# A change to a kernel

A Trainium2 kernel in Tile. Each change is traced through the code before it is run; then its result is given, and at the end why.

## The inputs

From the reference program:

~~~python
kernel_name = 'mk_gnn_resnorm_d1_gnn_r8_82d4e1'
~~~

The reference program's inputs, by name, type and shape:

~~~text
x: float32 [12500, 128]
src: int32 [200000]
dst: int32 [200000]
edge_attr_42: float32 [200000, 42]
edge_weight: float32 [200000]
node_vec: float32 [12500]
L0_gnn_w_rel1: float32 [10, 128, 128]
L0_gnn_root1: float32 [128, 128]
L0_gnn_b1: float32 [128]
L0_gnn_w_rel2: float32 [10, 128, 128]
L0_gnn_root2: float32 [128, 128]
L0_gnn_b2: float32 [128]
~~~

## The kernel

This version passes the check below. Parts that the changes do not touch are left out, as marked.

~~~python
from contextlib import ExitStack
import concourse.bass as bass
import concourse.tile as tile
from concourse import bass_isa, mybir
from concourse.bass import ds
from concourse.masks import make_identity
from concourse._compat import with_exitstack
F32 = mybir.dt.float32
BF16 = mybir.dt.bfloat16
I32 = mybir.dt.int32
AF = mybir.ActivationFunctionType
ALU = mybir.AluOpType
AX = mybir.AxisListType
PSUM = bass.MemoryType.PSUM
DRAM = bass.MemoryType.DRAM
DVE = mybir.EngineType.DVE
SP = mybir.EngineType.SP
P = 128
NREL = 10
EMB = 16
RS = 32
# ... lines 22 to 27 stand in the diff
OB = 7
GQ = 8
GB2 = 8
AHEAD = 1
BEHIND = 2
LAND = 2
DB = 8
Q = 32
L = 40
CT = 128
YB = 512
RN = 2 * YB
RT = 11
REACH = 560
SIGMAS = 4.25
BN = 2 * P
KSEEN = (3, 43)
KGAP = 44
HB = 4
SPLIT = 64
LEAD = 40
LAST = 40
READY = 5
NEAR = 4
GAPW = 112
LOW = 1 << 13
TOPN = (1 << 14) - 1
OFF = 80
EDGE = 2 * OFF + WN
RW = RN + EDGE
W = 128
GT = 125
EPS = 1e-5
FAR = 1 << 20
@with_exitstack
def rgcn_resnorm_kernel(ctx: ExitStack, tc: tile.TileContext, x, src, dst, attr, w_rel1, root1, b1,
                        w_rel2, root2, b2, out):
    nc = tc.nc
    N, C = x.shape
    E = src.shape[0]
    D = attr.shape[1]
    CE = CT * P
    NT = -(-E // P)
    NCH = -(-NT // CT)
    parts = [(t, min(QB, NT - t)) for t in range(0, NT, QB)]
    NPT = len(parts)
    CP = CT // QB
    NPAD = N + W
    starts = list(range(0, N - YB - 2 * P, BN))
# ... lines 77 to 96 left out
    def finished_in(k):
        return -(-done_after(k) // QB) - 1 + BEHIND
    K0, K1 = KSEEN
    seen_from = {k: QB * (finished_in(k) + READY) for k in range(K0, K1 + 1)}
    NR = min(P - 1, 1 + (NT - seen_from[K0]) // RT)
    T0 = NT - RT * NR
    NX = T0 + RT
    ER = RT * P
# ... lines 105 to 107 left out
        return starts[max((k for k in seen_from if seen_from[k] <= t), default=K0) + 1] if t >= NX else starts[KGAP + 1]
    dense = [1 - limit_of(t) / N for t in range(T0, NT)]
    mean = [sum(P * d for d in dense[r * RT:(r + 1) * RT]) for r in range(NR)]
    var = [sum(P * d * (1 - d) for d in dense[r * RT:(r + 1) * RT]) for r in range(NR)]
    cap_of = [min(ER, int(m + SIGMAS * v ** 0.5) + 1) for m, v in zip(mean, var)]
    def extents(a, b, base):
        to, at = [], base
        for r in range(a, b):
            m, d = sum(mean[a:r]), (SIGMAS ** 2 * sum(var[a:r])) ** 0.5
            e, g = sum(mean[a:r + 1]), (SIGMAS ** 2 * sum(var[a:r + 1])) ** 0.5
            to.append((max(base, int(base + m - d) - 1), int(base + e + g) + 3))
        return to
    def row_width(r):
        return int(max(11.6 / dense[t] for t in range(r * RT, r * RT + RT)) + 1.99) if r else GAPW
    def rows_at(u, at):
        rs = [r for r, (lo, hi) in at.items() if lo < u * P + P and hi > u * P]
        return (min(rs), max(rs)) if rs else (max(at), max(at))
    def nodes_at(u, at):
        a, b = rows_at(u, at)
        return STEP * (T0 + RT * a) - OFF, min(N - 1, STEP * (T0 + RT * (b + 1)) + OFF + WN)
    sections, slots, extent = [], 0, [{}, {}]
    for l, (a, last) in enumerate(((0, SPLIT), (SPLIT, NR))):
        while a < last:
            b = a + 1
            while b < last:
                at = dict(enumerate(extents(a, b + 1, 0), a))
                ns = [nodes_at(u, at) for u in range(-(-at[b][1] // P))]
                if max(hi - lo for lo, hi in ns) + row_width(b) > REACH:
                    break
                b += 1
            sections.append((a, slots))
            extent[l].update(enumerate(extents(a, b, slots), a))
            slots = extent[l][b - 1][1]
            a = b
        slots = -(-slots // P) * P
        if not l:
            UX = slots // P
    NT2 = slots // P
    def floor_of(t):
        return starts[sum(done_after(k) <= t for k in range(NBLK - 1))]
    def bounds(t):
        return max(0, t * STEP - OFF, floor_of(t)), min(N - 1, t * STEP + OFF)
    def bounds2(u):
        return nodes_at(u, extent[u >= UX])
    def width2(u):
        a, b = rows_at(u, extent[u >= UX])
# ... lines 154 to 159 stand in the diff
    small = ctx.enter_context(tc.tile_pool(name="small", bufs=2))
    ps_f = ctx.enter_context(tc.tile_pool(name="ps_f", bufs=2, space=PSUM))
    hD = dram.tile([N, C], F32, name="hD")
    hT = dram.tile([C, N], F32, name="hT")
    XH = dram.tile([2 * N, 2 * C], F32, name="XH")
    YD = dram.tile([(N + 1) * NREL, C], F32, name="YD")
    by_node = YD.rearrange("(n r) c -> n (r c)", r=NREL)
    SD = dram.tile([C, NREL, N], F32, name="SD")
    KD = dram.tile([1, L + NT * P + L], F32, name="KD")
    CN = dram.tile([1, NT * P], F32, name="CN")
    counts = dram.tile([RS, NPAD], F32, name="counts")
    fast = ctx.enter_context(ExitStack())
    keep = fast.enter_context(tc.tile_pool(name="keep", bufs=1))
    rows_ = fast.enter_context(tc.tile_pool(name="rows", bufs=2))
    lasting = fast.enter_context(tc.tile_pool(name="lasting", bufs=1))
    gathers = [lasting.tile([P, GQ * C], F32, name=f"g{i}") for i in range(GB)]
    hots_ = [lasting.tile([P, YB], F32, name=f"oh{i}") for i in range(OB)]
    staged = [lasting.tile([P, HB * C], F32, name=f"ys{i}") for i in range(2)]
    turn_of_ = {"g": 0, "oh": 0, "ys": 0}
    def next_of(kind, of):
        turn_of_[kind] += 1
        return of[(turn_of_[kind] - 1) % len(of)]
    first_layer = ExitStack()
    ps_z = first_layer.enter_context(tc.tile_pool(name="ps_z", bufs=1, space=PSUM))
    ps_c = first_layer.enter_context(tc.tile_pool(name="ps_c", bufs=1, space=PSUM))
    prep = first_layer.enter_context(tc.tile_pool(name="prep", bufs=1))
    eqp = first_layer.enter_context(tc.tile_pool(name="eqp", bufs=2))
    ident = const.tile([P, P], F32, name="ident")
    make_identity(nc, ident)
    idxE = keep.tile([P, NT], I32, name="idxE")
    keyE = keep.tile([P, NT], F32, name="keyE")
    wE = keep.tile([P, NT], F32, name="wE")
    moved = keep.tile([P, 2 * G], I32, name="moved")
    movedf = keep.tile([P, 2 * G], F32, name="movedf")
    cc = keep.tile([P, 2, NREL, RW], F32, name="cc")
    def chunk_rows(c):
        return min(CT, NT - c * CT)
    def rows_from(to, a, c, left, n):
        p = chunk_rows(c)
        last = c == NCH - 1
        full = p - 1 if last else p
        nc.sync.dma_start(to[:full, :n], bass.AP(a.tensor, a.offset + c * CE - left, [[P, full], [1, n]]))
        if last:
            m = n
            nc.sync.dma_start(to[full:p, :m], bass.AP(a.tensor, a.offset + E - P - left, [[P, 1], [1, m]]))
    behind = mybir.DependencyInfo(mybir.DependencyClass.NoSync, mybir.DependencyReason.SCHED_ONLY)
# ... lines 206 to 215 left out
    def turned(t, c, shift=0):
# ... lines 217 to 219 left out
        pt = ps_f.tile([P, YB], F32, name="pf")
        nc.tensor.transpose(pt[:, :p], t[:p], ident[:p, :p])
        return pt, t0, p
    def to_edges(to, at, c):
        pt, t0, p = at
        return early(c, nc.vector.tensor_copy(to[:, t0:t0 + p], pt[:, :p]))
    def sources_in(c):
        p = chunk_rows(c)
        s_i = prep.tile([P, P], I32, name="s_i")
# ... lines 229 to 243 left out
    pads = const.tile([P, L + 1], I32, name="pads")
# ... lines 245 to 254 left out
    nc.gpsimd.iota(low, pattern=[[0, 1]], base=16 * (STEP * T0 - OFF), channel_multiplier=16 * STEP * RT,
# ... lines 256 to 258 left out
    bank = ps_c.tile([P, YB], F32, name="bank")
    at = [0]
    def in_bank(n):
        at[0] += n
        assert at[0] <= YB
# ... lines 264 to 268 left out
    nc.vector.tensor_copy(identb, ident)
# ... lines 270 to 282 left out
    flag_i = const.tile([1, 1], I32, name="flag_i")
    b_i = keep.tile([NCH, CT], I32, name="b_i")
    b_r = keep.tile([NCH, CT], I32, name="b_r")
# ... lines 286 to 290 left out
    def places():
# ... lines 292 to 303 left out
        early(0, nc.vector.tensor_scalar(lows, lows, float(P), None, op0=ALU.mult))
# ... lines 305 to 313 left out
        lap_of = keep.tile([NCH, CT], I32, name="lap_of")
# ... lines 315 to 321 left out
        nc.vector.tensor_reduce(worst, off, axis=AX.X, op=ALU.max)
        nc.vector.tensor_tensor(fl[:NCH], fl[:NCH], worst, op=ALU.max)
    limit = keep.tile([P, RT], F32, name="limit")
    rooms = keep.tile([P, 2], F32, name="rooms")
    some = keep.tile([P, 1], F32, name="some")
    def more(to, r, by):
        nc.vector.tensor_scalar(some, place, r - 0.5, float(by), op0=ALU.is_gt, op1=ALU.mult)
        nc.vector.tensor_tensor(to, to, some, op=ALU.add)
    def row_limits():
        tiles = keep.tile([P, RT], F32, name="tiles")
        nc.vector.tensor_scalar(some, place, float(RT), float(T0), op0=ALU.mult, op1=ALU.add)
        nc.vector.tensor_scalar(tiles, columns[:, :RT], some, None, op0=ALU.add)
        nc.vector.memset(limit, 0.0)
        yield 1
        for k, t in seen_from.items():
            if k > K0:
                nc.vector.scalar_tensor_tensor(limit, tiles, t - 0.5, limit, op0=ALU.is_gt, op1=ALU.add)
            if k % 4 == 0:
                yield 1
        nc.vector.tensor_scalar(limit, limit, float(BN), float(starts[K0 + 1]), op0=ALU.mult, op1=ALU.add)
        nc.vector.memset(limit[:1], float(limit_of(T0)))
        yield 1
        nc.vector.tensor_scalar(tiles, limit, -P / N, float(P), op0=ALU.mult, op1=ALU.add)
        nc.vector.tensor_reduce(rooms[:, 0:1], tiles, axis=AX.X, op=ALU.add)
        nc.vector.tensor_tensor(tiles, tiles, tiles, op=ALU.mult)
        nc.vector.tensor_reduce(rooms[:, 1:2], tiles, axis=AX.X, op=ALU.add)
        nc.vector.scalar_tensor_tensor(rooms[:, 1:2], rooms[:, 1:2], -1 / P, rooms[:, 0:1], op0=ALU.mult, op1=ALU.add)
        nc.vector.tensor_scalar(rooms[:, 1:2], rooms[:, 1:2], SIGMAS ** 2, None, op0=ALU.mult)
        yield 1
# ... lines 351 to 353 left out
    def by_relation(a, b, limit=None):
        m, f = moved[:, :b - a], movedf[:, :b - a]
        idx, key = idxE[:, a:b], keyE[:, a:b]
        nc.vector.tensor_scalar(f, key, 0.0, float(KW - 1), op0=ALU.max, op1=ALU.min)
        nc.vector.tensor_scalar(m, f, 171.0, None, op0=ALU.mult)
        nc.vector.tensor_scalar(m, m, 11, None, op0=ALU.arith_shift_right)
        nc.vector.scalar_tensor_tensor(key, m, -float(WN), key, op0=ALU.mult, op1=ALU.add)
        nc.vector.scalar_tensor_tensor(m, idx, float(NREL), m, op0=ALU.mult, op1=ALU.add)
# ... lines 362 to 366 left out
    NC2 = -(-NT2 // P)
# ... lines 368 to 370 left out
    def tile_limits():
# ... lines 372 to 374 left out
        low_of = [-(-extent[r >= SPLIT][r][1] // P) for r in range(NR - 1)]
        low_of[SPLIT - 1] = UX
        high_of = [extent[r >= SPLIT][r][0] // P for r in range(1, NR)]
        for to, first in zip(reach_of, (low_of, high_of)):
            nc.vector.memset(to, 0.0)
            for i, t in enumerate(first):
                nc.vector.scalar_tensor_tensor(to, u, t - 0.5, to, op0=ALU.is_gt, op1=ALU.add)
                if i % 8 == 7:
                    yield 1
        nc.vector.memset(first_of, 0.0)
        was = 0
        for r, to in sections[1:]:
            more(first_of, r, to - was)
            was = to
        nc.vector.tensor_scalar(high, low, -1.0, float(16 * TOPN + 15), op0=ALU.mult, op1=ALU.add)
        a, b = reach_of
        nc.vector.tensor_scalar(a, a, -float(STEP * RT), float(TOPN - (STEP * T0 - OFF)), op0=ALU.mult, op1=ALU.add)
        nc.vector.tensor_scalar(b, b, float(STEP * RT), float(STEP * (T0 + RT) + OFF + WN), op0=ALU.mult, op1=ALU.add)
        nc.vector.tensor_scalar(b, b, float(N - 1), -1.0, op0=ALU.min, op1=ALU.mult)
        nc.vector.tensor_scalar(b, b, float(TOPN), None, op0=ALU.add)
        yield 1
    wsb, rsb, bsb = [], [], []
    def weights_in():
        for l, (wr, ro, bi) in enumerate(((w_rel1, root1, b1), (w_rel2, root2, b2))):
            t = const.tile([P, NREL, C], F32, name=f"w{l}")
            later(nc.sync.dma_start(t, wr.rearrange("r d o -> d r o")))
            wsb.append(t)
            t = const.tile([P, C], F32, name=f"root{l}")
            later(nc.sync.dma_start(t, ro))
            rsb.append(t)
            t = const.tile([P, 1], F32, name=f"b{l}")
            later(nc.sync.dma_start(t, bi.rearrange("(c o) -> c o", o=1)))
            bsb.append(t)
    def argmax(c, ty, v, p, n, pool, ri, top):
        early(c, nc.vector.tensor_reduce(top[:p], v, axis=AX.X, op=ALU.max))
        eq = pool.tile([P, n, NREL], F32, name="eq")
        nc.vector.tensor_tensor(eq[:p], v, top[:p, :, None].to_broadcast([p, n, NREL]), op=ALU.is_equal)
        nc.vector.tensor_tensor(eq[:p], eq[:p], ri[:p, None, :].to_broadcast([p, n, NREL]), op=ALU.mult)
        nc.vector.tensor_reduce(top[:p], eq[:p], axis=AX.X, op=ALU.max)
# ... lines 414 to 424 left out
    def types_in(c):
        p = chunk_rows(c)
        last = c == NCH - 1
        d_i = prep.tile([P, P + L + 1], I32, name="d_i")
# ... lines 429 to 436 left out
    def types_part(c, got, q):
# ... lines 438 to 440 left out
        if q + 2 < P // Q:
            got[2].append(attributes_in(c, q + 2))
    def types_out(c, got):
# ... lines 444 to 446 left out
        d_i, ty, _ = got
# ... lines 448 to 456 left out
    def keys_turned(c, got, d_f):
        p = chunk_rows(c)
        key = prep.tile([P, P], F32, name="key")
        nc.vector.tensor_scalar(key[:p], d_f[:p, :P], d_f[:p, 0:1], None, op0=ALU.subtract)
        nc.vector.scalar_tensor_tensor(key[:p], got[1][:p], float(WN), key[:p], op0=ALU.mult, op1=ALU.add)
        return turned(key, c)
    def checked(c, d_f):
# ... lines 464 to 470 left out
        nc.vector.tensor_reduce(f[:p, 0:1], bad[:p], axis=AX.X, op=ALU.max)
        nc.vector.tensor_tensor(f[:p, 1:2], d_f[:p, P - 1:P], d_f[:p, 0:1], op=ALU.subtract)
        nc.vector.tensor_scalar(f[:p, 1:2], f[:p, 1:2], float(WN) - 0.5, None, op0=ALU.is_gt)
        nc.vector.tensor_reduce(f[:p, 0:1], f[:p], axis=AX.X, op=ALU.max)
# ... lines 475 to 479 left out
    def keys_in(c):
# ... lines 481 to 483 left out
        if c == 0:
            ahead.append(d)
# ... lines 486 to 488 left out
    def same(c, kh, d):
# ... lines 490 to 495 left out
        nc.vector.tensor_tensor(eq[:p], kpP[:p, None, :R].to_broadcast([p, DB, R]), fore, op=ALU.is_equal)
        return eq
    def summed_up(c, eq, d, pc):
        p = window_of(c)[1]
        R = P + L
        if d == 1:
            pc = ps_f.tile([P, 4, P], F32, name="pf")
# ... lines 503 to 507 left out
    def weights_turned(c, held):
# ... lines 509 to 512 left out
        nc.vector.tensor_reduce(cn[:p], pc[:p].rearrange("p k e -> p e k"), axis=AX.X, op=ALU.add)
# ... lines 514 to 524 left out
    def prepared(c):
        got = types_in(c)
        s_i = sources_in(c + 1) if c + 1 < NCH else None
        yield 2
# ... lines 529 to 531 left out
        yield 1
        types_part(c, got, 1)
        yield LAND - 1
        if s_i is not None:
            to_edges(idxE, at, c + 1)
        yield 1
        types_part(c, got, 2)
        yield 1
        types_part(c, got, 3)
        yield 1
        d_f = types_out(c, got)
        at = keys_turned(c, got, d_f)
        yield 1
        checked(c, d_f)
        kh = keys_in(c)
        yield LAND - 1
        to_edges(keyE, at, c)
        pc = eq = None
        yield 1
        for d in range(1, L + 1, DB):
            eq = same(c, kh, d)
            yield 1
            pc = summed_up(c, eq, d, pc)
            yield 1
        yield LAND - 1
        held = [pc]
        del pc
        at = weights_turned(c, held)
        yield LAND
# ... lines 561 to 564 left out
    def rows_dma(sb, dr, k, store):
        n0, n, _ = block(k)
        full = n // P
        pairs = []
        if full:
            pairs.append((sb[:, :full], dr[n0:n0 + full * P, :].rearrange("(t p) c -> p t c", p=P)))
        if n % P:
            pairs.append((sb[:n % P, full], dr[n0 + full * P:n0 + n, :]))
        for a, b in pairs:
            nc.sync.dma_start(b, a) if store else nc.sync.dma_start(a, b)
    zero = const.tile([P, YB], F32, name="zero")
# ... lines 576 to 588 left out
    def features_in(k, l, xb):
# ... lines 590 to 595 left out
        pt = ps_f.tile([P, YB], F32, name="pf")
        for t, h in subs:
            nc.tensor.transpose(pt[:, t * P:t * P + h], xb[:h, t, :], ident[:h, :h])
        nc.scalar.activation(fT[:, :n], pt[:, :n], AF.Copy)
        return fT
    def summed(fT, k, l):
        n0, n, subs = block(k)
        po = ps_f.tile([P, YB], F32, name="pf")
        nc.tensor.matmul(po[:, :n], rsb[l], fT[:, :n], start=True, stop=False)
        nc.tensor.matmul(po[:, :n], ident, acc[:, n0:n0 + n], start=False, stop=True)
# ... lines 606 to 612 left out
    def block_rows(a, k, l):
        n0, n, subs = block(k)
        pr = ps_f.tile([P, 4, C], F32, name="pf")
        for t, h in subs:
            nc.tensor.transpose(pr[:h, t, :], a[:, t * P:t * P + h], ident)
# ... lines 618 to 627 left out
    def normed(k, xb, pr, held=None):
# ... lines 629 to 631 left out
        _, n, subs = block(k)
# ... lines 633 to 646 left out
    HELD = "clamped to a node on the chip"
    def cleared(l, k, h):
        n0, n, _ = block(k)
        o = n0 % RN
        H = NREL // 2
        nc.scalar.activation(cc[:, l, h * H:(h + 1) * H, o:o + n], zero[:, None, :n].to_broadcast([P, H, n]), AF.Copy)
    def sums_stored(k):
        n0, n, _ = block(k)
# ... lines 655 to 665 left out
    def projected(k, l, sums, w=None, f=None, po=None):
        n = block(k)[1]
        if po is None:
            po = ps_f.tile([P, YB], F32, name="pf")
# ... lines 670 to 674 left out
    def gathered(g, j, table, idx, n):
        nc.gpsimd.indirect_dma_start(out=g[:, j * C:(j + n) * C], out_offset=None, in_=table,
                                     in_offset=bass.IndirectOffsetOnAxis(ap=idx, axis=0))
    def hots(keys, weights, cols, n, m):
        oh = next_of("oh", hots_)
        for j in range(n):
            nc.vector.tensor_scalar(oh[:, j * m:(j + 1) * m], cols[:, :m], keys[:, j:j + 1], weights[:, j:j + 1],
                                    op0=ALU.is_equal, op1=ALU.mult)
        return oh
    def offsets(row, t0, n, limits, ring=True):
        lims = [limits(t0 + j) for j in range(n)]
        if ring:
            laps = [lap_of_tile(t0 + j) * RN for j in range(n)]
            lims = [(lo - a, hi - a) for (lo, hi), a in zip(lims, laps)]
            assert all(hi + WN <= RW for _, hi in lims)
        vals = nc.values_load_multi_w_load_instructions(
            row, engines=[DVE], min_val=min(a for a, _ in lims), max_val=max(b for _, b in lims),
            skip_runtime_bounds_check_because="clamped to these nodes on the chip")[1]
        return [nc.s_assert_within(v, a, b, skip_runtime_bounds_check_because="clamped to these nodes on the chip")
                for v, (a, b) in zip(vals, lims)]
    def sum_into(ls, zp, at, off, w):
        m = NREL * w
        if ls.stop - ls.start == 2:
            s = cc[:, :, :, ds(off, w)]
            z = zp[:, at:at + 2 * m].rearrange("c (l r n) -> c l r n", r=NREL, n=w)
        else:
            s = cc[:, ls.start, :, ds(off, w)]
            z = zp[:, at:at + m].rearrange("c (r n) -> c r n", n=w)
        nc.vector.tensor_tensor(s, s, z, op=ALU.add)
    class Later:
        def __init__(self):
            self.due = []
        def at(self, t, f):
            self.due.append((t, f))
        def run(self, t):
            while True:
# ... lines 711 to 724 left out
    def table_rows(a):
        n = min(2 * YB, N - a)
        h = n // P * P
        nc.scalar.dma_start(XH[a:a + n, :C], x[a:a + n, :])
        if h:
            nc.scalar.dma_start(XH[a:a + h, C:].rearrange("(t p) c -> p t c", p=P),
                                zero[:, None, :C].to_broadcast([P, h // P, C]))
        if n - h:
            nc.scalar.dma_start(XH[a + h:a + n, C:], zero[:n - h, :C])
    def layer_1():
# ... lines 735 to 738 left out
        def finish(k, t):
# ... lines 740 to 744 left out
            u = QB if t < NT else 0
# ... lines 746 to 752 left out
            def projected_rows(b, h, r):
                kept_rows()
                m = min(HB, NREL - r) * C
                yb = yb_ if u else next_of("zp", fixed)
                nc.tensor.matmul(yb[:h, :m], fin_a[k][:, b * P:b * P + h], wsb[1][:, r:r + m // C, :], start=True, stop=True)
                unkept.append(lambda: projected_kept(yb, b, h, r))
# ... lines 759 to 766 left out
            def rows_out(_):
                a = fin_a[k]
                pr = ps_f.tile([P, 4, C], F32, name="pf")
                n0, n, subs = block(k)
                for i, h in subs:
                    nc.tensor.transpose(pr[:h, i, :], a[:, i * P:i * P + h], ident)
                po.append(pr)
            def rows_kept(_):
# ... lines 775 to 779 left out
            def features_kept(_):
                n0, n, _ = block(k)
# ... lines 782 to 789 left out
            for j, (b, h, r) in enumerate(groups):
                i = 2 + j if k <= K1 else 1 + j
                todo.at(t + i * u, lambda _, b=b, h=h, r=r: projected_rows(b, h, r))
# ... lines 793 to 796 left out
            if both:
                todo.at(t + u, lambda _: sums_stored(k))
# ... lines 799 to 805 left out
            if k + 1 < NBLK - 1:
                def fetch(t):
                    xbs[k + 1] = rows_in(k + 1)
                def turn(t):
                    n0, n, subs = block(k + 1)
                    pt = ps_f.tile([P, YB], F32, name="pf")
                    for i, h in subs:
                        nc.tensor.transpose(pt[:, i * P:i * P + h], xbs[k + 1][:h, i, :], ident[:h, :h])
                    po.append(pt)
# ... lines 815 to 824 left out
        def kept_rows(_=None):
# ... lines 826 to 828 left out
        yb_ = ps_z.tile([P, YB], F32, name="yb")
# ... lines 830 to 832 left out
        for c in range(1, NCH):
            jobs.job(max(0, (c - 1) * CP - 3) * QB, prepared(c), QB)
        jobs.job(80 * QB, tile_limits(), 2 * QB)
        jobs.job(180 * QB, row_limits(), 2 * QB)
        for n, a in enumerate(range(0, N, 2 * YB)):
            jobs.at((1 + n * 5 // 2) * QB, lambda t, a=a: table_rows(a))
        jobs.at(0, lambda t: nc.scalar.dma_start(YD[:NREL], zero[:NREL, :C]))
        cuts = sorted({NX, NT, *(t for t in seen_from.values() if t > NX)})
        for a, b in zip(cuts, cuts[1:]):
            for m in range(a, b, G):
                jobs.at(max(0, a // QB - 14) * QB, lambda t, m=m, e=min(b, m + G): shifted_rows(m, e, limit_of(m)))
        jobs.at(90 * QB, lambda t: by_relation(T0, NX, limit_of(T0)))
        for n, a in enumerate(range(0, T0, 2 * G)):
            jobs.at((92 + 2 * n) * QB, lambda t, a=a: by_relation(a, min(T0, a + 2 * G)))
        for i, a in enumerate(range(0, NREL * RW, YB)):
            def wipe(t, a=a):
                m = min(YB, NREL * RW - a)
                nc.scalar.activation(cc[:, 1].rearrange("p r n -> p (r n)")[:, a:a + m], zero[:, :m], AF.Copy)
            jobs.at((2 + i) * QB, wipe)
        used = {}
        turn_of_["zp"] = 0
        fixed = [ps_z.tile([P, YB], F32, name=f"zp{i}") for i in range(4)]
        for p in range(-AHEAD, NPT + BEHIND):
# ... lines 856 to 860 left out
            t = p * QB
            if p < NPT:
# ... lines 863 to 868 left out
                slot = [p % 2 * QB + j if plain else 2 * (QB - 1 - j if turn else j) for j in range(n)]
# ... lines 870 to 880 left out
            def products(g, oh, slot, a, b):
                n = parts[p][1]
                for j in range(a, min(b, n)):
                    i = parts[p][0] + j
                    if j % 2 == 0:
                        zps[p, j // 2] = next_of("zp", fixed)
                    zp, o = zps[p, j // 2], j % 2 * 2 * KW
                    for l in (0, 1) if i >= NX else (0,):
                        nc.tensor.matmul(zp[:, o + l * KW:o + (l + 1) * KW], g[:, (slot[j] + l) * C:(slot[j] + l + 1) * C],
                                         oh[:, j * KW:(j + 1) * KW], start=True, stop=True)
            def sums(a, b, then=None):
# ... lines 892 to 896 left out
                if not a and t0 % CT == 0:
                    row = rows_.tile([1, CT], I32, name="row")
# ... lines 899 to 902 left out
                for j in range(a, min(b, n)):
                    i = t0 + j
                    if i and lap_of_tile(i) > lap_of_tile(i - 1):
                        ls = ALL if i >= NX else ONE
                        lap_begun(ls)
                        if lap_of_tile(i) * RN < lap:
                            todo.at(t + 3 * QB, lambda _, ls=ls: edge_cleared(ls))
# ... lines 910 to 912 left out
                if b < QB:
# ... lines 914 to 916 left out
                while done < NBLK and t0 + n >= done_after(done):
                    finish(done, t)
                    done += 1
            if p < NPT - 1:
                sums(0, 2)
                products(*made, 0, 2)
                todo.run(t - QB // 2)
                jobs.run(t)
                sums(2, QB)
                products(*made, 2, QB)
            else:
# ... lines 928 to 931 left out
                sums(2, QB, p < NPT and (lambda: products(*made, 2, QB)))
# ... lines 933 to 941 left out
    for a in range(0, NREL * RW, YB):
        m = min(NREL * RW - a, YB)
# ... lines 944 to 961 left out
    comp = fast.enter_context(tc.tile_pool(name="comp", bufs=1))
    home[0] = comp
    ps_y = fast.enter_context(tc.tile_pool(name="ps_y", bufs=1, space=PSUM))
    banks = [ps_y.tile([P, YB], F32, name=f"zy{i}") for i in range(3)]
    turn_of_["zp"] = 0
    masking = ExitStack()
    ps_m = masking.enter_context(tc.tile_pool(name="ps_m", bufs=1, space=PSUM))
    idxB = comp.tile([P, NT2], I32, name="idxB")
    keyB = comp.tile([P, NT2], F32, name="keyB")
    wB = comp.tile([P, NT2], F32, name="wB")
    rowB = comp.tile([1, NT2], I32, name="rowB")
    mask = ps_m.tile([P, 3 * YB], I32, name="go")
# ... lines 974 to 978 left out
    packed = comp.tile([P, -(-NT2 // P), 2 * P], F32, name="packed")
    edge = STEP * (T0 + RT * SPLIT)
    def brought_together(ready, first):
        EW = P + ER
        spans_ = {}
        at = 0
        for name, m in (("A", EW), ("X", EW), ("Y", EW), ("K", ER), ("S", ER), ("V", ER)):
            spans_[name] = flat[:NR, at:at + m]
            at += m
        A, X, Y, K, S, V = (spans_[n] for n in "AXYKSV")
        Z = comp.tile([P, P], F32, name="Z")[:NR]
        Si = S.bitcast(I32)
# ... lines 991 to 994 left out
        real = E - (NT - RT) * P
        nc.vector.memset(Si[:, real:], -1)
        for to, a, o in ((Si, src, 0), (A[:, P:], CN, 0), (K, KD, L)):
            whole = NR - 1 if to is Si else NR
            for r, n in ((0, NR // 16 * 16), (NR // 16 * 16, whole - NR // 16 * 16)):
                nc.sync.dma_start(to[r:r + n], bass.AP(a.tensor, a.offset + o + (T0 + r * RT) * P, [[ER, n], [1, ER]]))
            if whole < NR:
                nc.sync.dma_start(to[whole:NR, :real], bass.AP(a.tensor, a.offset + o + (NT - RT) * P, [[ER, 1], [1, real]]))
        tri = comp.tile([P, P], F32, name="tri")
        assert at <= FIRST - 4 * BN
        yield 1
# ... lines 1006 to 1008 left out
        for r, _ in sections[1:]:
            nc.vector.memset(tri[:r, r:], 0.0)
        yield 1
        nc.scalar.activation(A[:, :P], zero[:NR, :P], AF.Copy)
        nc.scalar.activation(X[:, :P], zero[:NR, :P], AF.Copy)
        nc.scalar.activation(Y[:, :P], zero[:NR, :P], AF.Copy)
        none = iotaM[:NR, 0:1].to_broadcast([NR, ER])
        lims = mask[:NR, :RT].bitcast(F32)
        nc.vector.tensor_copy(lims, limit[:NR])
        shaped = [a.rearrange("r (t e) -> r t e", e=P) for a in (skip, V, Si)]
        lims = lims[:, :, None].to_broadcast([NR, RT, P])
        nc.vector.tensor_tensor(shaped[0], shaped[2], lims, op=ALU.is_lt)
        for a in range(0, RT, 4):
            pt = ps_f.tile([P, YB], F32, name="pf")
            n = min(RT - a, 4)
# ... lines 1024 to 1029 left out
        yield 1
        before = mask[:NR, :ER].bitcast(F32)
        for j in range(RT):
            for a in range(0, ER, YB):
                lo, hi = max(a, j * P), min(a + YB, ER)
# ... lines 1035 to 1037 left out
            if j in (1, 4):
                yield 1
        nc.vector.scalar_tensor_tensor(A[:, P:], Si, 128.0, A[:, P:], op0=ALU.mult, op1=ALU.add)
        nc.vector.scalar_tensor_tensor(K, K, low[:NR], none, op0=ALU.subtract, op1=ALU.max)
        f = comp.tile([P, 4], F32, name="fB")
# ... lines 1043 to 1048 left out
        po = ps_f.tile([P, YB], F32, name="pf")
        nc.tensor.matmul(po[:NR, :3], tri[:NR, :NR], f[:NR, :3], start=True, stop=True)
        nc.vector.scalar_tensor_tensor(before, before, float(LOW), K, op0=ALU.mult, op1=ALU.add)
        yield 1
# ... lines 1053 to 1056 left out
        start = comp.tile([P, 4], I32, name="start")
# ... lines 1058 to 1062 left out
        d0, d1 = X.bitcast(I32), Y.bitcast(I32)
        nc.vector.scalar_tensor_tensor(d0[:, P:], before, f[:NR, 2:3], V, op0=ALU.add, op1=ALU.mult)
        yield 1
        go, gl = mask[:NR, :EW - KW], Z.bitcast(I32)
        assert 64 < KW < P
        for s in range(11):
# ... lines 1069 to 1078 left out
            yield 1
            c = max(m, KW)
            for to, a in ((d1, d0), (A, A)):
                if near:
                    nc.vector.copy_predicated(to[:, l - m:KW - m], gl[:, l:KW], a[:, l:KW])
                nc.vector.copy_predicated(to[:, c - m:EW - m], go[:, c - KW:], a[:, c:])
            d0, d1 = d1, d0
            yield 1
# ... lines 1087 to 1097 left out
        yield 1
        n = -(-NT2 // P)
        assert sorted(first) == list(range(n))
        hots = [t[:, :EW].rearrange("r (c t) -> r c t", t=P) for t in (X, Y)]
        both = bass.AP(A.tensor, A.offset, [A.ap[0], [far, 2], [1, EW]])
        def put(i, c):
            u0, u1 = c * P, min(NT2, c * P + P) - 1
            p = u1 + 1 - u0
            m = max(-(-(P - 1 + cap_of[r]) // P) for r in range(rows_at(u0, extent[u0 >= UX])[0], rows_at(u1, extent[u1 >= UX])[1] + 1))
            assert m * P <= EW
            o = i * (EW // P)
            assert o + EW // P <= EW - KW
            qc = mask[:, o:o + EW // P].bitcast(F32)
            nc.vector.tensor_scalar(qc[:NR, :m], columns[:NR, :m], f[:NR, 3:4], -float(u0), op0=ALU.add, op1=ALU.add)
            hot = hots[i % 2]
            nc.vector.tensor_tensor(hot[:, :m], columns[:NR, None, :].to_broadcast([NR, m, P]),
                                    qc[:NR, :m, None].to_broadcast([NR, m, P]), op=ALU.is_equal)
            pp = ps_f.tile([P, YB], F32, name="pf")
            for j in range(m):
                nc.tensor.matmul(pp[:p, :2 * P], hot[:, j, :p], both[:, :, j * P:(j + 1) * P], start=(j == 0), stop=(j == m - 1))
            nc.scalar.activation(packed[:p, c], pp[:p, :2 * P], AF.Copy)
        put(0, first[0])
        yield 1
        head = listed(first[0])
        for i, c in enumerate(first[1:]):
            put(i + 1, c)
            next(head, None)
            yield 1
        for _ in head:
            yield 1
        ready.add(first[0])
        for c in first[1:]:
            yield from listed(c)
            ready.add(c)
    def listed(c):
        u0 = c * P
        p = min(P, NT2 - u0)
        la, lk = packed[:, c, :P], packed[:, c, P:]
        li = comp.tile([P, P], I32, name="li")
        s_f = comp.tile([P, P], F32, name="bs_f")
        nc.vector.tensor_copy(li[:p], la[:p])
        si = comp.tile([P, P], I32, name="si")
        ki = comp.tile([P, P], I32, name="ki")
        dn = comp.tile([P, P], F32, name="dn")
        nc.vector.tensor_scalar(si[:p], li[:p], 7, None, op0=ALU.arith_shift_right)
        nc.vector.tensor_scalar(s_f[:p], si[:p], float(N - 1), float(NREL), op0=ALU.min, op1=ALU.mult)
        nc.vector.tensor_copy(ki[:p], lk[:p])
        nc.vector.tensor_scalar(si[:p], ki[:p], 15, None, op0=ALU.bitwise_and)
        nc.vector.tensor_tensor(s_f[:p], s_f[:p], si[:p], op=ALU.subtract)
        nc.vector.tensor_scalar(s_f[:p], s_f[:p], NREL + 15.0, NREL * N + NREL - 1.0, op0=ALU.add, op1=ALU.min)
        ps = ps_f.tile([P, YB], F32, name="pf")
# ... lines 1149 to 1155 stand in the diff
                if vals[i] != vals[i - 1]:
                    nc.vector.tensor_scalar(b[:, 3:4], place, i - 0.5, float(vals[i] - vals[i - 1]), op0=ALU.is_gt, op1=ALU.mult)
                    nc.vector.tensor_tensor(to, to, b[:, 3:4], op=ALU.add)
# ... lines 1159 to 1167 stand in the diff
        pk = ps_f.tile([P, YB], F32, name="pf")
        nc.tensor.transpose(pk[:, :p], key[:p], ident[:p, :p])
        v = comp.tile([P, P], F32, name="vB")
# ... lines 1171 to 1177 stand in the diff
        w = comp.tile([P, P], F32, name="tri")
        nc.vector.tensor_scalar(w[:p], li[:p], 1.0, None, op0=ALU.max)
        nc.vector.reciprocal(w[:p], w[:p])
        nc.vector.tensor_tensor(w[:p], w[:p], v[:p], op=ALU.mult)
        yield 1
        nc.vector.tensor_copy(keyB[:, u0:u0 + p], pk[:, :p])
        pw = ps_f.tile([P, YB], F32, name="pf")
        nc.tensor.transpose(pw[:, :p], w[:p], ident[:p, :p])
        yield 1
        nc.vector.tensor_copy(wB[:, u0:u0 + p], pw[:, :p])
        yield 1
    def flagged():
        pf = ps_f.tile([P, YB], F32, name="pf")
        nc.tensor.transpose(pf[0:1, :P], fl, ident)
        flag_f = const.tile([1, 1], F32, name="flag_f")
        nc.vector.tensor_reduce(flag_f, pf[0:1, :P], axis=AX.X, op=ALU.max)
# ... lines 1194 to 1208 stand in the diff
            order = []
            while sum(u[2] for u in order) < LEAD:
                order.append(rest[0].pop(0))
            end = []
            while sum(u[2] for u in end) < LAST:
                end.insert(0, rest[0].pop())
            owed = 0.0
            while rest[0] or rest[1]:
                l = 1 if rest[1] and (not rest[0] or owed >= 0) else 0
                if l and not rest[0]:
# ... lines 1219 to 1225 stand in the diff
            mean += 1
        bunches = [(False, t, min(QB, b - t), WN) for a, b in ((T0, NX), (0, T0)) for t in range(a, b, QB)]
        plain = len(bunches)
        bunches += order
        NB = len(bunches)
        issued = [0]
        for _, _, n, _ in bunches:
            issued.append(issued[-1] + n)
        NG = issued[-1]
        def reach(b):
            second, t0, n, w = b
            r = [(bounds2 if second else bounds)(t) for t in range(t0, t0 + n)]
            return min(lo for lo, _ in r), max(hi for _, hi in r) + w
        reaches = [reach(b) for b in bunches]
        cuts = list(range(0, N, BN)) + [a for a in range(0, N, P) if abs(a - edge) < BN]
        cuts = sorted(set(cuts))
        ranges.append([(a, b - a) for a, b in zip(cuts, cuts[1:] + [N])])
        NB2 = len(cuts)
        touching = [[p for p, (lo, hi) in enumerate(reaches) if lo < a + n and hi > a] for a, n in ranges[-1]]
        done_at = [1 + max(t) for t in touching]
        first_at = [min(t) for t in touching]
        AH, BE = 3, 2
        todo, jobs = Later(), Later()
        finals = sorted(range(NB2), key=lambda k: (done_at[k], k))
        heavy = [k for k in finals if block(k)[0] + block(k)[1] > first_sum]
        opening = issued[plain - AH]
        due_at = [issued[max(0, first_at[k] - AH - 2)] for k in range(NB2)]
        for j, k in enumerate(heavy):
            due_at[k] = min(due_at[k], opening + 12 * j - 12)
        begin = sorted(range(NB2), key=lambda k: (due_at[k], k))
        xs = [comp.tile([P, 2, C], F32, name=f"x{i}") for i in range(3)]
        vs = [every[:, FIRST - 4 * BN:FIRST - 3 * BN].rearrange("p (t c) -> p t c", c=C)]
        os_ = [comp.tile([P, 2, C], F32, name=f"o{i}") for i in range(2)]
        hs = [every[:, FIRST - (i + 1) * BN:FIRST - i * BN] for i in range(3)]
        held = [every[:, i * NREL * BN:(i + 1) * NREL * BN].rearrange("p (r n) -> p r n", r=NREL) for i in range(2)]
        turn_of_.update(x=0, v=0, o=0, h=0, sd=0)
        xbs, fTs, sds = {}, {}, {}
        whole, alone = set(), []
        def features_in_turn(j):
            if j < NB2:
                k = begin[j]
                n0, n, _ = block(k)
                fTs[k] = next_of("h", hs)
                nc.sync.dma_start(fTs[k][:, :n], hT[:, n0:n0 + n])
        def begun(j):
            k = begin[j]
            n0, n, _ = block(k)
            po = ps_f.tile([P, YB], F32, name="pf")
# ... lines 1274 to 1280 left out
        def seen_in(j):
            if j < len(heavy):
                k = heavy[j]
                n0, n, _ = block(k)
                sds[k] = next_of("sd", held)
                nc.sync.dma_start(sds[k][:, :, :n], SD[:, :, n0:n0 + n])
        def seen(j, i):
            k = heavy[j]
            n0, n, _ = block(k)
# ... lines 1290 to 1292 left out
            def added(_):
# ... lines 1294 to 1296 left out
        def finish(j):
# ... lines 1298 to 1300 left out
            pr = ps_f.tile([P, 4, C], F32, name="pf")
            for b, h in subs:
                nc.tensor.transpose(pr[:h, b, :], acc2[:, n0 + b * P:n0 + b * P + h], ident)
            normed(k, xbs.pop(k), pr, (next_of("v", vs), next_of("o", os_)))
            rows_in_turn(j + 3)
        rowP = comp.tile([1, 2 * CT], I32, name="rowP")
# ... lines 1307 to 1315 left out
                flag_i[0:1, 0:1], min_val=0, max_val=1, skip_runtime_bounds_check_because=HELD)[1][0]
        flag_value = []
        flag = None
        gs, ohs, zps, offs = {}, {}, {}, {}
        used_ = {}
        ready = set()
        wanted = list(dict.fromkeys(c for second, t0, n, _ in bunches if second for c in (t0 // P, (t0 + n - 1) // P)))
        jobs.job(0, brought_together(ready, wanted), QB)
        made = i = ended = begins = 0
        opened = None
        for p in range(-AH, NB + BE):
            if p == plain - AH:
                assert wanted[0] in ready
                masking.close()
                ps_n = fast.enter_context(tc.tile_pool(name="ps_n", bufs=1, space=PSUM))
                banks[:] = [next_of("zp", banks) for _ in banks] + [ps_n.tile([P, YB], F32, name=f"zq{j}") for j in range(2)]
                turn_of_["zp"] = 0
                alone.append(ps_n.tile([P, YB], F32, name="alone"))
                for j in range(len(heavy)):
                    todo.at(i + 6 + 12 * j, lambda i, j=j: seen(j, i))
            if p + AH < NB:
                second, t0, n, w = bunches[p + AH]
                keys, weights = (keyB, wB) if second else (keyE, wE)
                assert not second or {t0 // P, (t0 + n - 1) // P} <= ready
                ohs[p + AH] = hots(keys[:, t0:t0 + n], weights[:, t0:t0 + n], columns, n, w)
            if p == -AH:
                jobs.run(0)
            while begins < NB2 and due_at[begin[begins]] <= i:
                begun(begins)
                begins += 1
            if p < 0:
                continue
            if p < NB:
                second, t0, n, w = bunches[p]
                oh = ohs.pop(p)
                zps[p] = zp = next_of("zp", banks)
                for j in range(n):
                    if made % GQ == 0:
                        g = next_of("g", gathers)
                        turn = used_[id(g)] = 1 - used_.get(id(g), 1)
                    at = GQ - 1 - made % GQ if turn else made % GQ
                    made += 1
                    t = t0 + j
                    if second:
                        gathered(g, at, YD[:, :], idxB[:, t:t + 1], 1)
                    else:
                        gathered(g, at, YD[:NREL * (limit_of(t) + 1), :] if t >= T0 else YD[:, :], idxE[:, t:t + 1], 1)
# ... lines 1363 to 1370 stand in the diff
                flagged()
                flag = i
            elif flag is not None and not flag_value and i >= flag + 20 * QB:
                flag_value.append(flag_loaded())
            jobs.run(i)
            if opened is None and wanted[0] in ready:
                opened = i
                for j in range(2):
# ... lines 1379 to 1385 stand in the diff
                            m = min(GB2, (UX if t < UX else NT2) - t)
                            assert {t // P, (t + m - 1) // P} <= ready
                            vals = offsets(rowB[:, t:t + m], t, m, bounds2, False)
                        else:
                            m = min(GB2, (NX if t >= T0 else T0) - t)
                            vals = offsets(rowP[:, t:t + m], t, m, bounds, False)
                        offs = {k: v for k, v in offs.items() if k[0] and (k[1] >= UX) != (t >= UX)}
                        offs.update({(second, t + d): v for d, v in enumerate(vals)})
                    s = acc2[:, ds(offs[second, t], w)]
                    nc.vector.tensor_tensor(s, s, zps[q][:, j * w:(j + 1) * w], op=ALU.add)
                del zps[q]
            todo.run(i)
            summed_to = min(zps, default=min(p + 1, NB))
            while ended < NB2 and done_at[finals[ended]] <= summed_to and (finals[ended] in whole or finals[ended] not in heavy):
                finish(ended)
                ended += 1
        assert not jobs.due and not todo.due and ended == NB2
        return flag_value[0]
    flag = layer_2()
    in_order.close()
    fast.close()
    gp = ctx.enter_context(tc.tile_pool(name="gp", bufs=2))
    ga = ctx.enter_context(tc.tile_pool(name="ga", bufs=1))
    home[0] = ga
    gps = ctx.enter_context(tc.tile_pool(name="gps", bufs=1, space=PSUM))
    acc = ga.tile([P, NPAD], F32, name="acc")
    def window(b0, k):
        return nc.s_assert_within(b0 + k * W, 0, N - 1, skip_runtime_bounds_check_because=(
            "a tile's last window starts at or before its greatest node"))
    def relations(ty, dt):
        o = gp.tile([P, RS], dt, name="rel" + ("b" if dt == BF16 else "f"))
        nc.vector.tensor_scalar(o, iota[:, :RS], ty, None, op0=ALU.is_equal)
        return o
    def each_tile(before, stages):
        with tc.For_i(0, E, GT) as e:
            d_i = gp.tile([P, 1], I32, name="gd_i")
            nc.sync.dma_start(d_i[:GT], dst[ds(e, GT)].rearrange("(e o) -> e o", o=1))
            a = gp.tile([P, 1, D], F32, name="ga")
            nc.sync.dma_start(a[:GT, 0], attr[ds(e, GT), :])
            ty = gp.tile([P, 1], F32, name="gty")
            nc.vector.memset(ty, 0.0)
            argmax(2, ty[:GT], a[:GT, :, EMB:EMB + NREL], GT, 1, gp, riota,
                   gp.tile([P, 1], F32, name="gtop"))
            d = gp.tile([P, 1], F32, name="gd")
            mx = gp.tile([P, 2], F32, name="gmx")
            nc.vector.memset(d, -1.0)
            nc.vector.memset(mx[:, 1:2], -float(FAR))
# ... lines 1433 to 1440 left out
            bw = gp.tile([P, 2], I32, name="gbw")
# ... lines 1442 to 1461 left out
    def g_count(d, rel, off):
        oh = gp.tile([P, W], BF16, name="gohb")
        nc.vector.tensor_scalar(oh, iota, d, None, op0=ALU.is_equal)
        pc = gps.tile([P, W], F32, name="gpc")
        nc.tensor.matmul(pc[:RS], rel, oh, start=True, stop=True)
        nc.vector.tensor_tensor(acc[:RS, ds(off, W)], acc[:RS, ds(off, W)], pc[:RS], op=ALU.add)
    def g_before(table):
        def before(e, ty):
            rel = relations(ty, F32)
            pt = gps.tile([P, P], F32, name="gpt")
            nc.tensor.transpose(pt[:RS], rel, ident)
# ... lines 1473 to 1476 left out
            s_i = gp.tile([P, 1], I32, name="gs_i")
# ... lines 1478 to 1480 left out
            nc.gpsimd.indirect_dma_start(out=g[:GT], out_offset=None, in_=table,
                                         in_offset=bass.IndirectOffsetOnAxis(ap=s_i[:GT], axis=0))
# ... lines 1483 to 1494 left out
    def g_messages(l):
        def messages(st):
            _, v, g, ty = st
# ... lines 1498 to 1500 left out
            for r in range(NREL):
# ... lines 1502 to 1506 left out
                nc.tensor.transpose(pt, gr, ident)
# ... lines 1508 to 1514 left out
    def g_add(d, ms, off):
        oh = gp.tile([P, W], F32, name="gohf")
        nc.vector.tensor_scalar(oh, iota, d, None, op0=ALU.is_equal)
        pc = gps.tile([P, W], F32, name="gpc")
        nc.tensor.matmul(pc, ms, oh, start=True, stop=True)
# ... lines 1520 to 1535 left out
def kernel(**inputs):
# ... lines 1537 to 1543 left out
    for name in _INS:
        a = _np.ascontiguousarray(inputs[name])
        arrays[f"in_{name}_dram"] = a
        args.append(nc.dram_tensor(f"in_{name}_dram", a.shape, _mybir.dt.from_np(a.dtype), kind="ExternalInput").ap())
    shape = _np.shape(inputs["x"])
    args.append(nc.dram_tensor("out_0_dram", shape, _mybir.dt.float32, kind="ExternalOutput").ap())
# ... lines 1550 to 1553 left out
~~~

## The check

Each version is built for the chip and then run in the instruction-level simulator with its race detector on. The run must end, and the outputs must be finite and agree with the reference within bounds. A version can fail by a data race, a semaphore race, a deadlock, NaN or inf, wrong values, a read of memory that it has not written, or a refusal by the build. The simulator fills memory that was never written with NaN and refuses most reads of bytes that still belong to an earlier tile. Tile gives a tile its slot at its first write; tiles of one tag take their slots in the order in which the code first writes them, while other ready work may be reordered; a deadlock over slots is found when the kernel is built. The race detector takes semaphore waits and drains, with what follows from them, as order. Queue order serves between TensorE's matmuls and transposes, except in the row-tile case below; on another engine it does not order a compute instruction's write after an earlier compute instruction's read, whatever the distance. It also counts as data races, when nothing orders them, two engines on one PSUM bank and 32-partition quadrant, reads included; two matmuls from different row tiles of one tiling mode into one bank and quadrant; and two Pool instructions in which different Q7 cores both read or both write the same 16 partitions, the cores being counted from each operand's start partition. A wait on an engine's compute instruction covers its earlier compute instructions. Most reads of SBUF or PSUM bytes last written under another tensor's name are refused, padding included.

## Change 1, to the kernel above

~~~diff
--- before.py
+++ after.py
@@ -22,6 +22,7 @@
 WN = 12
 KW = NREL * WN
 WMAX = 120
+GROUPS = ((4, 38.6), (2, 20.8))
 G = 16
 QB = 4
 GB = 6
@@ -154,6 +155,21 @@
         w = max(row_width(r) for r in range(a, b + 1))
         assert w <= WMAX
         return w
+    def group_at(u, end):
+        for n, m in GROUPS:
+            if u % P + n <= P and u + n <= end:
+                a, b = rows_at(u, extent[u >= UX])[0], rows_at(u + n - 1, extent[u >= UX])[1]
+                if a:
+                    w = int(m / min(dense[a * RT:(b + 1) * RT]) + 2.99)
+                    if w <= WMAX:
+                        return n, w
+        return 1, width2(u)
+    groups2, u = [], 0
+    while u < NT2:
+        n, w = group_at(u, UX if u < UX else NT2)
+        groups2.append((u, n, w))
+        u += n
+    width_of = {u + j: w for u, n, w in groups2 for j in range(n)}
     const = ctx.enter_context(tc.tile_pool(name="const", bufs=1))
     dram = ctx.enter_context(tc.tile_pool(name="dram", bufs=1, space=DRAM))
     fin = ctx.enter_context(tc.tile_pool(name="fin", bufs=1))
@@ -1149,7 +1165,8 @@
         nc.tensor.transpose(ps[:, :p], s_f[:p], ident[:p, :p])
         nc.vector.tensor_scalar(si[:p], ki[:p], 4, None, op0=ALU.arith_shift_right)
         b = comp.tile([P, 4], F32, name="bB")
-        bi = comp.tile([P, 1], I32, name="biB")
+        key = comp.tile([P, P], F32, name="keyb")
+        firsts, lasts = key[0:1], dn[0:1]
         def by_tile(to, vals):
             nc.vector.memset(to, float(vals[0]))
             for i in range(1, p):
@@ -1159,9 +1176,27 @@
         nc.vector.tensor_reduce(b[:p, 0:1], si[:p], axis=AX.X, op=ALU.max)
         nc.vector.tensor_scalar(b[:p, 0:1], b[:p, 0:1], reach_of[1][:p, c:c + 1], reach_of[0][:p, c:c + 1],
                                 op0=ALU.max, op1=ALU.min)
-        nc.vector.tensor_scalar(bi[:p], b[:p, 0:1], -1.0, float(TOPN), op0=ALU.mult, op1=ALU.add)
-        nc.scalar.dma_start(rowB[:, u0:u0 + p], bi[:p])
-        key = comp.tile([P, P], F32, name="keyb")
+        pb = ps_f.tile([P, YB], F32, name="pf")
+        nc.tensor.transpose(pb[0:1, :p], b[:p, 0:1], ident[:p, :p])
+        yield 1
+        runs = []
+        for u, n, _ in groups2:
+            if u0 <= u < u0 + p:
+                if runs and runs[-1][1] == n:
+                    runs[-1][2] += 1
+                else:
+                    runs.append([u - u0, n, 1])
+        for a, n, m in runs:
+            to = firsts[:, a:a + m * n]
+            if n == 1:
+                nc.vector.tensor_copy(to, pb[0:1, a:a + m])
+            else:
+                nc.vector.tensor_reduce(lasts[:, :m], pb[0:1, a:a + m * n].rearrange("p (m n) -> p m n", n=n), axis=AX.X, op=ALU.max)
+                nc.vector.tensor_copy(to.rearrange("p (m n) -> p m n", n=n), lasts[:, :m, None].to_broadcast([1, m, n]))
+        nc.tensor.matmul(pb[:p, P:P + 1], firsts[:, :p], ident[0:1, 0:1], start=True, stop=True)
+        nc.vector.tensor_scalar(rowB[:, u0:u0 + p], firsts[:, :p], -1.0, float(TOPN), op0=ALU.mult, op1=ALU.add)
+        yield 1
+        nc.vector.tensor_copy(b[:p, 0:1], pb[:p, P:P + 1])
         nc.vector.tensor_scalar(key[:p], si[:p], -1.0, b[:p, 0:1], op0=ALU.mult, op1=ALU.add)
         yield 1
         nc.vector.tensor_copy(idxB[:, u0:u0 + p], ps[:, :p])
@@ -1171,7 +1206,7 @@
         nc.vector.tensor_scalar(v[:p], la[:p], 0.5, None, op0=ALU.is_gt)
         nc.vector.tensor_tensor(dn[:p], key[:p], v[:p], op=ALU.mult)
         nc.vector.tensor_reduce(b[:p, 1:2], dn[:p], axis=AX.X, op=ALU.max)
-        by_tile(b[:, 2:3], [width2(u) - 0.5 for u in range(u0, u0 + p)])
+        by_tile(b[:, 2:3], [width_of[u] - 0.5 for u in range(u0, u0 + p)])
         nc.vector.tensor_tensor(b[:p, 1:2], b[:p, 1:2], b[:p, 2:3], op=ALU.is_gt)
         nc.vector.tensor_tensor(fl[:p], fl[:p], b[:p, 1:2], op=ALU.max)
         nc.vector.tensor_scalar(li[:p], li[:p], P - 1, None, op0=ALU.bitwise_and)
@@ -1194,15 +1229,7 @@
         nc.vector.tensor_copy(flag_i, flag_f)
     def layer_2():
         def units(a, b):
-            u, r = a, []
-            while u < b:
-                w = width2(u)
-                n = 1
-                while u + n < b and n < min(QB, YB // w) and width2(u + n) == w:
-                    n += 1
-                r.append((True, u, n, w))
-                u += n
-            return r
+            return [(True, u, n, w) for u, n, w in groups2 if a <= u < b]
         walks = [units(0, UX), units(UX, NT2)]
         def taken_in_turns(mean):
             rest = [list(walk) for walk in walks]
@@ -1219,7 +1246,7 @@
                     return None
                 u = rest[l].pop(0)
                 order.append(u)
-                owed = min(owed + u[2] * (mean - 3 * u[3] - 125), mean)
+                owed = min(owed + u[2] * (mean - 3 * u[3] / u[2] - 125), mean)
             return order + end
         mean = 125
         while not (order := taken_in_turns(mean)):
@@ -1363,8 +1390,9 @@
                     gs[j] = g, at
                 for j in range(n):
                     g, at = gs.pop(j)
-                    nc.tensor.matmul(zp[:, j * w:(j + 1) * w], g[:, at * C:(at + 1) * C], oh[:, j * w:(j + 1) * w],
-                                     start=True, stop=True)
+                    o = 0 if second else j * w
+                    nc.tensor.matmul(zp[:, o:o + w], g[:, at * C:(at + 1) * C], oh[:, j * w:(j + 1) * w],
+                                     start=not second or j == 0, stop=not second or j == n - 1)
                 i = issued[p + 1]
             if flag is None and i >= NG - 28 * QB:
                 assert not jobs.due
@@ -1379,7 +1407,7 @@
                     seen_in(j)
             for q in [q for q in sorted(zps) if q <= p - (1 if p >= NB - 4 else BE)]:
                 second, t0, n, w = bunches[q]
-                for j in range(n):
+                for j in range(1 if second else n):
                     t = t0 + j
                     if (second, t) not in offs:
                         if second:
~~~

### Trace

1. The hunks in order.
 - `GROUPS`: two (tiles, width numerator) pairs.
 - `group_at`, `groups2`, `width_of`: partition the compacted tiles 0..NT2 into runs of 4, 2 or 1 tiles with one width.
 - `listed`: `biB` goes, `keyb` moves up, `firsts = key[0:1]` and `lasts = dn[0:1]` are added.
 - `listed`: the DMA into `rowB` is replaced by a transpose into `pb` (tag `pf` of `ps_f`, 2 bufs), DVE work on row 0, a K=1 matmul into `pb[:p, P:P+1]`, a DVE write of `rowB`, and two more yields.
 - `by_tile` takes `width_of`.
 - `units` and `owed` use the groups.
 - The product matmuls of `second` bunches accumulate at offset 0.
 - The sum loop takes one sum per group.

2. Grouping. `u % P + n <= P` keeps a group in one 128-tile chunk, and `u + n <= end` keeps it on one side of UX. With u=124, n=4 fits (128); with u=126, 4 fails and 2 fits. A partial last chunk ends at NT2, which is also `end`. Each group therefore lies inside one `listed(c)`. `runs` joins neighbours of equal n, so `a:a + m*n` is contiguous and every column 0..p-1 of `firsts` is written before the matmul reads it. This closes.

3. Can a group's offset leave its range? `si` holds reversed nodes, so the group maximum is the least node. Each tile is clamped first by `reach_of`. The first tile has the lowest bound of the group, so the minimum stays at or above its lower limit, and it is no greater than the tile's own value. A later tile's loaded value may fall under that tile's own assertion, but `for j in range(1 if second else n)` uses only the value of t0, and the assertions carry a skip reason. The load's `min_val` is the minimum over the window. The write ends at most at N-1+120, below NPAD = N+128. This closes.

4. Empty slots. An empty slot has la=0, so its weight and its flag term are multiplied by v=0. An empty tile is clamped to the lowest reversed value and cannot raise the group's maximum. A group wider than w raises the flag through `width_of[u] - 0.5`, which selects the general path. Closed.

5. Products. For n=4, w<=120: `hots` fills 480 of 512 columns, with `columns[:, :m]` at m<=128. The matmuls for j=0..3 go to `zp[:, 0:w]` with start on j=0 and stop on j=3. The bank is one of the ring `banks` and belongs to this bunch alone, so no other `start` clears its bits between. The first matmul overwrites and the next three add. The sum reads `[0:w]`. For n=1 it is as before. Values close.

6. New operands. The transpose takes [p,1] to [1,p] at partition 0. The next matmul has `firsts[:, :p]` as a [1,p] stationary and `ident[0:1, 0:1]` moving, giving [p,1] in column 128 of the same bank. Its input depends on the DVE reads of columns 0..p-1, so PE does not write the bank during those reads. `start=True` clears bits and not data, and nothing accumulates there. The DVE reads PSUM with one PSUM input. `lasts` in `dn` is dead before `dn[:p]` is rewritten, and `firsts` is read before `key[:p]` is rewritten; Tile tracks both. Closed.

7. Slots of `pf`. There are two. In `listed`, `ps` is first written by `nc.tensor.transpose(ps[:, :p], s_f[:p], ...)` and last read by `nc.vector.tensor_copy(idxB[:, u0:u0 + p], ps[:, :p])`. Before the change one yield lay between, with `ps` alone live, so one slot stayed free. Now `pb` is written before the first new yield and last read by `nc.vector.tensor_copy(b[:p, 0:1], pb[:p, P:P + 1])` after the second. Across two yields both slots are held. Does anything else take a `pf` there?

8. It does. In `brought_together` the loop runs `put(i + 1, c)`, `next(head, None)`, `yield 1`. Trip 0: put 1 takes a slot and ACT frees it; next(head) writes `ps` (slot A) and `pb` (slot B), and stops at the first new yield. Trip 1: put 2 asks for `pp`, a third `pf`, whose first matmul must wait for A or B. Then next(head) issues the reduce, the K=1 matmul and the `rowB` write. Trip 2 brings put 3, then `copy b`, `key`, and a yield; trip 3 finally brings the `idxB` copy. This needs at least three chunks. `begun`, called between the job steps, also takes a `pf` (`po`).

9. Is it a cycle? With engine order kept as written: PE has `pp` of put 2 waiting for a slot, with the K=1 matmul behind it. Slot B is freed by `copy b`, which needs that matmul. Slot A is freed by the `idxB` copy, which stands behind `copy b` on DVE. So `pp` waits for A or B, both wait for the K=1 matmul, and that waits behind `pp`. This closes into a cycle.

10. Can the scheduler break it? By data alone the `idxB` copy is ready once `ps` is transposed; if it may move ahead, A is freed and `pp` proceeds. Against that, the kernel closes a context named `in_order` only after `layer_2()`, declares NoSync `SCHED_ONLY` edges as `behind`, and places its reads by hand with LAND and yields, which suggests that written order is kept. The lines that open `in_order` are left out, so this is likely and not shown.

11. Order of bunches. `taken_in_turns` raises `mean` until it succeeds, and NG is unchanged, so the `todo` times hold. Two more yields per chunk delay readiness by at most 8 tiles each against a plain phase of NX tiles; `assert wanted[0] in ready` has room. `reach` spans the whole group plus w, so `done_at` is safe.

12. Weighing. Grouping, clamping, accumulation and operands close. What remains is the third `pf` request while `ps` and `pb` are both held across yields. Kept in written order it stops the build's slot allocation; with free reordering it resolves. The forecast is a deadlock over slots, with real doubt because the ordering context is unseen.

Verdict before the run: it deadlocks (chance of passing: 42 in 100).

### Result

The version deadlocked.

~~~text
DeadlockException: Deadlock detected!
Tile pf_20175 (needed by I-20176, InstMatmult from kernel.py::1133) is waiting for a slot of tag 'pf' (without tag= or offset=, a tile's tag is its name) of pool 'ps_f' (bufs=2); all of that tag's slots are held by pf_20123, pf_20130.
If the tiles on a line above must be live at the same time, raise bufs= for their tag or give some of them another tag.
  line 1578, in kernel: with _tile.TileContext(nc) as tc:
~~~

## Trying a fix

Steps 8 and 9 found it: `pf_20175`, wanted by `put`'s `InstMatmult` at line 1133, lacks a slot while `pf_20123` and `pf_20130`, evidently `ps` and `pb`, fill `bufs=2`. The `idxB` copy must release `ps` before `pb` is written; bank count then stays unchanged.

~~~diff
--- before.py
+++ after.py
@@ -1177,4 +1177,5 @@
         nc.vector.tensor_scalar(b[:p, 0:1], b[:p, 0:1], reach_of[1][:p, c:c + 1], reach_of[0][:p, c:c + 1],
                                 op0=ALU.max, op1=ALU.min)
+        nc.vector.tensor_copy(idxB[:, u0:u0 + p], ps[:, :p])
         pb = ps_f.tile([P, YB], F32, name="pf")
         nc.tensor.transpose(pb[0:1, :p], b[:p, 0:1], ident[:p, :p])
@@ -1200,5 +1201,4 @@
         nc.vector.tensor_scalar(key[:p], si[:p], -1.0, b[:p, 0:1], op0=ALU.mult, op1=ALU.add)
         yield 1
-        nc.vector.tensor_copy(idxB[:, u0:u0 + p], ps[:, :p])
         pk = ps_f.tile([P, YB], F32, name="pf")
         nc.tensor.transpose(pk[:, :p], key[:p], ident[:p, :p])
~~~

The last use of `ps` now precedes `pb` and every yield, so `listed` carries only one `pf` across a yield, as before the change; `put` and `begun` have the other slot. The copy needs only the transpose of `s_f` and writes the same columns of `idxB`. Remaining risk: another `pf` user in left-out lines, or a fault in the grouped sums that the deadlock hid. Passing is more likely than not. Chance of passing: 80 in 100.

The patched version passed the check.

The run confirms that releasing `ps` before `pb` is written removes the slot deadlock, and that the version with the grouped sums passes the check; it was not run on a chip. It cures the fault and keeps the whole change, with `bufs=2` untouched. It gives up the yields between the transpose of `ps` and its read. No other printed place needs the same mend.

## Why change 1 failed

The rule comes from the message and the check's text: a tile needs a free slot of its tag at its first write, and a slot comes free only after the last use of the tile that holds it. Before the change `listed` held `ps` alone across its yield, so `put` found the other slot. In the patched version `ps` and `pb` are never held together across a yield.

On a chip. The build stops while the instructions are being ordered, so no program exists and nothing reaches a chip.

The trace in hindsight. The forecast was right. Steps 7 to 9 decided it, and they hold. The recount adds that `ps` was held across three yields, one more than `pb`. Step 10 rested on left-out lines, those that open `in_order`, and left open whether the `idxB` copy could move ahead. The result settles that the order found gave no such escape, though not which edge held it. The patched version writes that copy ahead of `pb` and passes.

To carry over. When a change adds a tile to a generator whose steps alternate with other users of the same tag, count the tiles live at every yield, including the caller's next first write, against `bufs`. Then check whether each release needs an instruction written after that first write.
